# A change to a kernel

A Trainium2 kernel in raw Bass. Each change is traced through the code before it is run; then its result is given, and at the end why.

## The inputs

From the reference program:

~~~python
kernel_name = 'mk_conv_preact_d4_conv_nchw2048_r4_1588b6'
~~~

The reference program's inputs, by name, type and shape:

~~~text
x: float32 [4, 512, 16, 32]
L0_conv_gate_w: float32 [8, 512]
L0_conv_w1: float32 [8, 1024, 512]
L0_conv_w2: float32 [8, 512, 1024]
L0_conv_w3: float32 [8, 1024, 512]
L1_conv_w3: float32 [512, 1, 3]
L1_conv_w7: float32 [512, 1, 7]
L1_conv_w15: float32 [512, 1, 15]
L1_conv_w_mix: float32 [32, 96]
L2_conv_w3: float32 [512, 1, 3]
L2_conv_w7: float32 [512, 1, 7]
L2_conv_w15: float32 [512, 1, 15]
L2_conv_w_mix: float32 [32, 96]
L3_conv_w3: float32 [512, 1, 3]
L3_conv_w7: float32 [512, 1, 7]
L3_conv_w15: float32 [512, 1, 15]
L3_conv_w_mix: float32 [32, 96]
~~~

## The kernel

This version passes the check below. Parts that the changes do not touch are left out, as marked.

~~~python
import concourse.bass as bass
from concourse import mybir
from contextlib import ExitStack
P = 128
BATCH, SEQ, D, F, E = 4, 512, 512, 1024, 8
QUARTERS = SEQ // P
TILES = BATCH * QUARTERS
TOKENS = BATCH * SEQ
TOP_K = 2
KD = D // P
KF = F // P
GROUP = SEQ // 32
# ... lines 13 to 20 stand in the diff
SCALES = (3, 7, 15)
GROUPS = D // HD
COLS = SEQ
SPAN = GROUP_LANES
SPANS = COLS // SPAN
GROUP_SIZE = GROUP * D
PAIR = 2
LEAD = 4
SCALE_AT = (0, (SCALES[0] + 8) * HD, (SCALES[0] + SCALES[1] + 16) * HD)
LAGS = (sum(SCALES) + 8 * len(SCALES)) * HD
CHUNKS_PER_LAYER = GROUPS * HD // P
CHUNKS = 2 * (E - 1)
FILTERS_FREE = 32
def windows(s):
    return (SCALES[s] + 1) // QUARTERS + 1
# ... lines 36 to 59 left out
PIECE_OF = {(j, pair): max(i for i, (group, part) in enumerate(PIECES) if group == j and same_batches(part, pair))
            for j in range(GROUPS) for pair in (0, 1, None)}
def last_use(l, i):
    j, pair = PIECES[i]
    return max(n for n, (layer, h, part) in enumerate(TASKS)
# ... lines 65 to 68 left out
for _i, (_l, _h) in enumerate(HEAD_SEQUENCE):
# ... lines 70 to 75 left out
    RING_AFTER.append(max((_n + 1 for _n, (_layer, _head, _) in enumerate(TASKS)
                           if _old and (_layer, _head) == HEAD_SEQUENCE[_old[-1]]), default=None))
    RING_COUNT.append((_l + 1) * QUARTERS * len(head_runs(_h)))
BANKS = 5
SCALED = 2
SQUARES = 5
SQUARE_AT = {h: n for hs in ((11, 12, 13, 14, 15), (6, 7, 8, 9, 10), (0, 1, 2, 3, 4), (5,)) for n, h in enumerate(hs)}
# ... lines 83 to 92 left out
STORES = ((7, 11, 16, range(BATCH)), (12, 6, 11, range(BATCH)), (18, 0, 6, range(PAIR)),
          (18, 0, 3, range(PAIR, BATCH)), (21, 3, 6, range(PAIR, BATCH)))
# ... lines 95 to 100 left out
        def sb(name, shape):
            return ctx.enter_context(nc.sbuf_tensor(name, shape, f32))
# ... lines 103 to 107 left out
def wait_apart(eng, semaphore, value, counter):
    eng.wait_ge(semaphore, value)
    eng.sem_inc(counter, 1)
def experts_part(nc, x, gate_wT, w13T, w2T, acc, ident, group_mean, taps, mixT, filters, filters_out):
    f32, f32r, i32, u32 = mybir.dt.float32, mybir.dt.float32r, mybir.dt.int32, mybir.dt.uint32
    ALU, ACT, AX = mybir.AluOpType, mybir.ActivationFunctionType, mybir.AxisListType
    x_rows = x.rearrange("b (p q) h w -> b p q (h w)", q=QUARTERS)
    x_by_row = x.rearrange("b t h w -> (b t) (h w)")
    with ExitStack() as ctx:
        def sb(name, shape, dt=f32):
            return ctx.enter_context(nc.sbuf_tensor(name, shape, dt))
        def ps(name, shape):
            return ctx.enter_context(nc.psum_tensor(name, shape, f32))
        def sem(name):
            return ctx.enter_context(nc.semaphore(name))
        w13_raw = sb("w13_raw", [P, KD, 2, F])
        w13_hi = sb("w13_hi", [P, KD, 2, F], f32r)
        w13_lo = sb("w13_lo", [P, KD, 2, F], f32r)
        w2_raw = sb("w2_raw", [P, KF, D])
        w2_hi = sb("w2_hi", [P, KF, D], f32r)
        w2_lo = sb("w2_lo", [P, KF, D], f32r)
        rows = sb("rows", [P, TILES, D])
        block_row = sb("block_row", [P, D])
        logits_T = block_row[0:E, :]
        xT_hi = sb("xT_hi", [P, KD, P], f32r)
        xT_lo = sb("xT_lo", [P, KD, P], f32r)
# ... lines 134 to 138 left out
        from_row = sb("from_row", [P, COLUMNS], i32)
        to_row = sb("to_row", [P, 1 + COLUMNS], i32)
        row_value = sb("row_value", [P, VALUES, 1 + COLUMNS])
        fetch = sb("fetch", [P, 1], i32)
        put = sb("put", [P, 1], i32)
        gate_sb = sb("gate_sb", [P, KD, E])
        early_w2 = w2_raw[:, :, :].rearrange("p k n -> p (k n)")
        late_rows = rows[:, :, :].rearrange("p i n -> p (i n)")
        filter_sb = late_rows[:, 0:4 * LAGS].rearrange("p (i s n) -> p i s n", i=2, s=2)
        taps_sb = late_rows[:, 4 * LAGS:4 * LAGS + CHUNKS * sum(SCALES)].rearrange("p (c k) -> p c k", c=CHUNKS)
# ... lines 149 to 160 stand in the diff
        bn = sb("bn", [P, BATCH, QUARTERS, 6])
        mv = sb("mv", [P, BATCH, 2])
        gmv = sb("gmv", [P, BATCH, 2])
        dev = sb("dev", [P, BATCH, 2])
        rstd = sb("rstd", [P, BATCH, 4])
        ids = sb("ids", [P, TILES])
        pad_id = sb("pad_id", [P, 1])
        rev = sb("rev", [P, E])
        thresholds = sb("thresholds", [P, TILES])
        eq, score, pick1, pick2, lg2, mask, slot = (
            hidden[:, n * P:(n + 1) * P].rearrange("p (i e) -> p i e", e=E) for n in range(7))
        both_picks, both_slots = (hidden[:, n * P:(n + 2) * P].rearrange("p (j i e) -> p j i e", j=TOP_K, e=E) for n in (2, 0))
        restart, totals, running = (
            silu[:, n * P:(n + 1) * P].rearrange("p (e i) -> p e i", i=TILES) for n in range(3))
        from_here, ones, slot_row = (silu[:, n * P:(n + 1) * P] for n in range(3, 6))
        best = silu[:, 6 * P:7 * P].rearrange("p (n i) -> p n i", n=8)
        over = silu[:, 7 * P:8 * P].rearrange("p (e n) -> p e n", e=E)
        nblocks = sb("nblocks", [P, 4, E])
        slot_id = sb("slot_id", [P, TOP_K, TILES], i32)
        slot_low = sb("slot_low", [P, TOP_K, TILES])
        slot_base = sb("slot_base", [P, TOP_K, TILES])
        block_row_at = sb("block_row_at", [P, COLUMNS])
        pick_weight = sb("pick_weight", [P, TOP_K, TILES])
# ... lines 184 to 187 left out
        hT_ps = ps("hT_ps", [P, KF, P])
        y_ps = ps("y_ps", [P, 512])
        def logits_bank(b):
            return up_ps[:, 0, :] if b == BATCH - 1 else y_ps
        gate_banks = [gate_ps[:, n, :] for n in range(2)] + [
            hT_ps[:, n * 4:n * 4 + 4, :].rearrange("p k n -> p (k n)") for n in range(2)]
        x_in = [sem(f"x_in{b}") for b in range(BATCH)]
# ... lines 195 to 206 left out
        gate_done = sem("gate_done")
        logits_T_ok = sem("logits_T_ok")
        logits = sem("logits")
        ranks = sem("ranks")
        mask_ready = sem("mask_ready")
        gap_ready = sem("gap_ready")
        exped = sem("exped")
# ... lines 214 to 221 stand in the diff
        put_ok = sem("put_ok")
        row_ok = sem("row_ok")
        w13_in = [sem(f"w13_in{k}") for k in range(KD)]
        w2_in = [sem(f"w2_in{k}") for k in range(2)]
        w13_hi_ok = sem("w13_hi_ok")
        w13_ok = sem("w13_ok")
        w2_hi_ok = sem("w2_hi_ok")
# ... lines 229 to 241 left out
        values_ok = sem("values_ok")
# ... lines 243 to 259 left out
        def last_block_of(eng, e):
            return eng.value_load(table[0:1, bass.ds(e, 1)], min_val=0, max_val=MAX_BLOCKS - 1)
        def all_blocks(eng, new_expert, body, after_first):
            def one_expert(e, first):
                if not isinstance(e, int):
                    new_expert(e, first)
                body(e, first, True)
                after_first(e, first)
                last = last_block_of(eng, e)
                with eng.If(last > first):
                    with eng.Fori(first + 1, last + 1) as g:
                        body(e, g, False)
            one_expert(0, 0)
            with eng.Fori(1, E) as e:
                one_expert(e, last_block_of(eng, e - 1) + 1)
        @block.sync
        def _(sp):
            for b in range(BATCH):
                sp.dma_start(rows[:, b * QUARTERS:(b + 1) * QUARTERS, 0:D], x_rows[b]).then_inc(x_in[b], 16)
            for k in range(KD):
                load_w13(sp, 0, k)
            sp.wait_ge(values_done, 1)
# ... lines 282 to 285 left out
            with sp.Fori(1, E) as e:
                for k in range(KD):
                    sp.wait_ge(w13_ok, (e - 1) * KD + k + 1)
# ... lines 289 to 291 left out
                for half in range(2):
                    sp.wait_ge(w2_ok, (e - 1) * 2 + half + 1)
                    sp.wait_ge(w13_in[KD - 2 + half], 16 * (e + 1))
# ... lines 295 to 300 left out
        def _(pool):
            steps = [0]
            def step(ins):
                steps[0] += 1
                ins.then_inc(pool_step, 1)
                pool.wait_ge(pool_step, steps[0])
# ... lines 307 to 323 left out
            step(nc.gpsimd.iota(pad_id[:, :], pattern=[[0, 1]], base=TOKENS + 1, channel_multiplier=1,
                                allow_small_or_imprecise_dtypes=True))
            step(nc.gpsimd.iota(ids[:, :].rearrange("p (b q) -> p b q", q=QUARTERS),
                                pattern=[[SEQ, BATCH], [1, QUARTERS]], base=1, channel_multiplier=QUARTERS,
                                allow_small_or_imprecise_dtypes=True))
            step(nc.gpsimd.iota(block_row_at[:, :], pattern=[[P, COLUMNS]], base=0, channel_multiplier=0,
# ... lines 330 to 332 left out
            step(nc.gpsimd.iota(thresholds[:, :], pattern=[[P, TILES]], base=0, channel_multiplier=0,
# ... lines 334 to 339 left out
            pool.wait_ge(w13_in[KD - 1], 16)
# ... lines 341 to 343 left out
            def fetch_rows(g):
                at = slice(g, g + 1) if isinstance(g, int) else bass.ds(g, 1)
                nc.gpsimd.tensor_copy(fetch[:, :], from_row[:, at]).then_inc(fetch_ok, 1)
# ... lines 347 to 350 left out
            def add_block(g):
                nc.gpsimd.tensor_copy(put[:, :], to_row[:, bass.ds(g + 1, 1)]).then_inc(put_ok, 1)
                wait_apart(pool, put_ok, g + 1, passed)
                wait_apart(pool, y_ok, g + 1 + FREE, passed)
                pool.indirect_dma_start(
                    out=acc[:, :], out_offset=bass.IndirectOffsetOnAxis(put[:, 0:1].bitcast(u32), 0),
                    in_=y_row[:, :], in_offset=None, compute_op=ALU.add).then_inc(added, 16)
                wait_apart(pool, added, 16 * (g + 1), y_free)
            pool.wait_ge(route_ok, 1)
# ... lines 360 to 367 stand in the diff
                if isinstance(g, int):
                    return
                pool.wait_ge(xT_done, g + 1)
                fetch_rows(g + 1)
                with pool.If(g > 1):
                    add_block(g - 2)
            all_blocks(pool, lambda e, g: None, body, lambda e, g: None)
# ... lines 375 to 379 left out
        def _(act):
            act.sem_inc(y_ok, FREE)
            act.dma_start(gate_sb[:, :, :], gate_wT).then_inc(gate_in, 16)
            def root(b):
                act.wait_ge(rooted, 2 * b + 1)
                nc.scalar.activation(rstd[:, b, 1:2], rstd[:, b, 0:1], ACT.Sqrt).then_inc(rooted, 1)
            def copy_gate_xT(b):
                if b >= 2:
                    act.wait_ge(gate_done, b - 1)
                for k in range(KD):
                    act.wait_ge(gxT_ps, KD * b + k + 1)
# ... lines 391 to 396 left out
            for b in range(BATCH):
# ... lines 398 to 401 left out
            copy_logits_T(BATCH - 1)
            act.wait_ge(gap_ready, 1)
            nc.scalar.activation(best[:, 3, :], best[:, 2, :], ACT.Exp).then_inc(exped, 1)
            def split_w13(e, g0):
                for k in range(KD):
                    act.wait_ge(w13_in[k], 16 * (e + 1))
                    if not isinstance(e, int):
                        act.wait_ge(up_done, g0 * KD + (k + 1 - KD))
                    nc.scalar.activation(w13_hi[:, k], w13_raw[:, k], ACT.Copy).then_inc(w13_hi_ok, 1)
            def split_w2(e, g0):
                if not isinstance(e, int):
                    act.wait_ge(down_done, g0 + FREE)
                for half in range(2):
                    act.wait_ge(w2_in[half], 16 * (e + 1))
                    k = slice(half * KF // 2, (half + 1) * KF // 2)
                    nc.scalar.activation(w2_hi[:, k], w2_raw[:, k], ACT.Copy).then_inc(w2_hi_ok, 1)
            def after_first(e, g0):
                split_w2(e, g0)
                if not isinstance(e, int):
# ... lines 421 to 426 left out
            def hT_high(g):
                act.wait_ge(hT_done, g + 1)
                act.wait_ge(down_done, g + FREE)
                nc.scalar.activation(hT_hi[:, :, :], hT_ps[:, :, :], ACT.Copy).then_inc(hT_hi_ok, 1)
            def weigh_y(g):
                act.wait_ge(down_done, g + 1 + FREE)
                act.wait_ge(y_free, g + FREE)
                nc.scalar.activation(y_row[:, :], y_ps[:, :], ACT.Copy,
                                     scale=row_value[:, 2, bass.ds(g + 1, 1)]).then_inc(y_ok, 1)
            def body(e, g, first):
                if not isinstance(g, int):
                    with act.If(g > 1):
                        weigh_y(g - 2)
                    hT_high(g - 1)
                act.wait_ge(up_done, KD * (g + 1))
                if not isinstance(g, int):
# ... lines 443 to 451 stand in the diff
            weigh_y(g - 1)
            hT_high(g)
            weigh_y(g)
        @block.vector
        def _(dve):
            steps = [0]
            def step(ins):
                steps[0] += 1
                ins.then_inc(d_step, 1)
                dve.wait_ge(d_step, steps[0])
            def flush():
                dve.wait_ge(d_step, steps[0])
            def count(ins):
                steps[0] += 1
                ins.then_inc(d_step, 1)
            def lane_statistics(b):
                dve.wait_ge(x_in[b], 16)
                for q in range(QUARTERS):
                    count(nc.vector.bn_stats(bn[:, b, q, :], rows[:, b * QUARTERS + q, 0:D]))
                flush()
                nc.vector.bn_aggr(mv[:, b, :], bn[:, b, :, :].rearrange("p q s -> p (q s)")).then_inc(averaged, 1)
            def deviation(b):
                dve.wait_ge(stat_ps, 2 * b + 1)
                step(nc.vector.tensor_copy(gmv[:, b, :], up_ps[:, 0, 2 * b:2 * b + 2]))
                step(nc.vector.tensor_scalar(dev[:, b, 0:1], mv[:, b, 0:1], gmv[:, b, 0:1], None, ALU.subtract))
                nc.vector.tensor_tensor(dev[:, b, 1:2], dev[:, b, 0:1], dev[:, b, 0:1], ALU.mult).then_inc(centred, 1)
            def variance(b):
                dve.wait_ge(stat_ps, 2 * b + 2)
                nc.vector.tensor_scalar(rstd[:, b, 0:1], up_ps[:, 1, b:b + 1], gmv[:, b, 1:2], EPS, ALU.add, ALU.add).then_inc(rooted, 1)
            def normalise(b):
                dve.wait_ge(rooted, 2 * b + 2)
                step(nc.vector.reciprocal(rstd[:, b, 2:3], rstd[:, b, 1:2]))
                r = rows[:, b * QUARTERS:(b + 1) * QUARTERS, 0:D]
                nc.vector.tensor_scalar(r, r, gmv[:, b, 0:1], rstd[:, b, 2:3], ALU.subtract, ALU.mult).then_inc(normed, 1)
            dve.sem_inc(filters_out, FILTERS_FREE)
            for b in range(BATCH):
                lane_statistics(b)
# ... lines 489 to 494 stand in the diff
                step(nc.vector.tensor_reduce(best[:, top, t], source[:, t], axis=AX.X, op=ALU.max))
                step(nc.vector.tensor_tensor(eq[:, t, :], source[:, t], best[:, top, t, None].to_broadcast(bc), ALU.is_equal))
                step(nc.vector.tensor_tensor(score[:, t, :], eq[:, t, :], rev[:, None, :].to_broadcast(bc), ALU.mult))
                step(nc.vector.tensor_reduce(best[:, which, t], score[:, t, :], axis=AX.X, op=ALU.max))
                step(nc.vector.tensor_tensor(onehot[:, t], score[:, t, :], best[:, which, t, None].to_broadcast(bc), ALU.is_equal))
            for first_batch, end_batch in ((0, BATCH - 1), (BATCH - 1, BATCH)):
                dve.wait_ge(logits, end_batch)
                t = slice(first_batch * QUARTERS, end_batch * QUARTERS)
                lg = logits_bank(first_batch)[:, 0:TILES * E].rearrange("p (i e) -> p i e", e=E)
                pick(lg, 0, 6, pick1, t)
                step(nc.vector.scalar_tensor_tensor(lg2[:, t, :], pick1[:, t, :], LOW, lg[:, t], ALU.mult, ALU.add))
                pick(lg2, 1, 7, pick2, t)
                nc.vector.tensor_tensor(mask[:, t, :], pick1[:, t, :], pick2[:, t, :], ALU.add).then_inc(mask_ready, 1)
            nc.vector.tensor_tensor(best[:, 2, :], best[:, 1, :], best[:, 0, :], ALU.subtract).then_inc(gap_ready, 1)
            dve.wait_ge(exped, 1)
# ... lines 510 to 516 stand in the diff
                                              restart[:, :, :].rearrange("p e i -> p (e i)"),
                                              totals[:, :, :].rearrange("p e i -> p (e i)"), 0.0, ALU.mult, ALU.add))
            step(nc.vector.tensor_tensor(over[:, :, :], running[:, :, TILES - 1:TILES].to_broadcast([P, E, TILES]),
                                         thresholds[:, None, :].to_broadcast([P, E, TILES]), ALU.is_gt))
            step(nc.vector.tensor_reduce(nblocks[:, 0, :], over[:, :, :], axis=AX.X, op=ALU.add))
            step(nc.vector.tensor_tensor_scan(nblocks[:, 1, :], ones[:, 0:E], nblocks[:, 0, :], 0.0, ALU.mult, ALU.add))
            step(nc.vector.tensor_tensor(nblocks[:, 2, :], nblocks[:, 1, :], nblocks[:, 0, :], ALU.subtract))
            nc.vector.tensor_scalar(table[0:1, 0:E], nblocks[0:1, 1, :], 1.0, None, ALU.subtract).then_inc(table_ready, 1)
            step(nc.vector.tensor_scalar(nblocks[:, 3, :], nblocks[:, 2, :], float(P), None, ALU.mult))
            step(nc.vector.tensor_tensor(running[:, :, :], running[:, :, :], nblocks[:, 3, :, None].to_broadcast([P, E, TILES]), ALU.add))
            step(nc.vector.tensor_tensor(slot[:, :, :], running[:, :, :].rearrange("p e i -> p i e"),
                                         hT_ps[:, 0, :].rearrange("p (i e) -> p i e", e=E), ALU.subtract))
            step(nc.vector.tensor_tensor(both_slots, slot[:, None, :, :].to_broadcast([P, TOP_K, TILES, E]), both_picks, ALU.mult))
            step(nc.vector.tensor_reduce(best[:, 6:8, :], both_slots, axis=AX.X, op=ALU.add))
            step(nc.vector.tensor_copy(slot_id[:, :, :], best[:, 6:8, :]))
            step(nc.vector.tensor_scalar(slot_id[:, :, :], slot_id[:, :, :], P - 1, None, ALU.bitwise_and))
            step(nc.vector.tensor_copy(slot_low[:, :, :], slot_id[:, :, :]))
            step(nc.vector.tensor_tensor(slot_base[:, :, :], best[:, 6:8, :], slot_low[:, :, :], ALU.subtract))
            wide = [P, TILES, COLUMNS]
            for j in range(TOP_K):
                count(nc.vector.tensor_tensor(at_block[:, j], block_row_at[:, None, :].to_broadcast(wide),
                                              slot_base[:, j, :, None].to_broadcast(wide), ALU.is_equal))
                nc.vector.tensor_tensor(place[:, j], slot_row[:, None, :].to_broadcast([P, TILES, P]),
                                        slot_low[:, j, :, None].to_broadcast([P, TILES, P]), ALU.is_equal).then_inc(place_ok, 1)
# ... lines 541 to 566 stand in the diff
                nc.vector.tensor_scalar(block_row[:, :], block_row[:, :], row_value[:, 0, at], row_value[:, 1, at],
                                        ALU.subtract, ALU.mult).then_inc(row_ok, 1)
            def split_w13(e, g0, chunks=range(KD)):
                for k in chunks:
                    dve.wait_ge(w13_hi_ok, KD * e + (k + 1))
                    nc.vector.tensor_tensor(w13_lo[:, k], w13_raw[:, k], w13_hi[:, k].bitcast(f32),
                                            ALU.subtract).then_inc(w13_ok, 1)
            def split_w2(e, g0):
                for half in range(2):
                    dve.wait_ge(w2_hi_ok, 2 * e + (half + 1))
                    k = slice(half * KF // 2, (half + 1) * KF // 2)
                    nc.vector.tensor_tensor(w2_lo[:, k], w2_raw[:, k], w2_hi[:, k].bitcast(f32),
                                            ALU.subtract).then_inc(w2_ok, 1)
            def after_first(e, g0):
                split_w2(e, g0)
                if isinstance(e, int):
# ... lines 583 to 586 left out
                for i in range(2):
                    c = bass.ds(e * 2 + (i - 2), 1)
                    tap = 0
                    for s, k in enumerate(SCALES):
                        at = SCALE_AT[s] + (QUARTERS - 1) * HD
                        last = nc.vector.tensor_tensor(
                            filter_sb[:, i, 1, at:at + k * HD].rearrange("p (k d) -> p k d", d=HD),
                            taps_sb[:, c, tap:tap + k].rearrange("p o k -> p (o k)")[:, :, None].to_broadcast([P, k, HD]),
                            mix_sb[:, c, s, :].to_broadcast([P, k, HD]), ALU.mult)
                        tap += k
                    last.then_inc(product_ok, 1)
                for i in range(2):
                    dve.wait_ge(filter_hi_ok, e * 2 + (i - 1))
                    nc.vector.tensor_tensor(filter_sb[:, i, 1].bitcast(f32r), filter_sb[:, i, 1], filter_sb[:, i, 0],
                                            ALU.subtract).then_inc(filter_ok, 1)
            def xT_low(g):
                dve.wait_ge(xT_hi_ok, g + 1)
                nc.vector.tensor_tensor(xT_lo[:, :, :].rearrange("p a n -> p (a n)"), xT_ps[:, :],
                                        xT_hi[:, :, :].rearrange("p a n -> p (a n)").bitcast(f32), ALU.subtract).then_inc(xT_ok, 1)
            def hT_low(g):
                dve.wait_ge(hT_hi_ok, g + 1)
                nc.vector.tensor_tensor(hT_lo[:, :, :], hT_ps[:, :, :], hT_hi[:, :, :].bitcast(f32),
                                        ALU.subtract).then_inc(hT_ok, 1)
# ... lines 610 to 616 stand in the diff
                nc.vector.tensor_tensor(hidden[:, :].rearrange("p (a n) -> p a n", a=2),
# ... lines 618 to 628 stand in the diff
            pe.sem_inc(down_done, FREE)
            pe.wait_ge(pool_step, 5)
            def group_means(b):
                pe.wait_ge(averaged, b + 1)
                nc.tensor.matmul(up_ps[:, 0, 2 * b:2 * b + 2], group_mean[:, :], mv[:, b, :], start=True, stop=True).then_inc(stat_ps, 1)
            def group_deviation(b):
                pe.wait_ge(centred, b + 1)
                nc.tensor.matmul(up_ps[:, 1, b:b + 1], group_mean[:, :], dev[:, b, 1:2], start=True, stop=True).then_inc(stat_ps, 1)
            def transpose_batch(b):
                pe.wait_ge(normed, b + 1)
                for k in range(KD):
                    if b:
                        pe.wait_ge(gxT_sb, KD * (b - 1) + k + 1)
                    for q in range(QUARTERS):
                        last = nc.tensor.transpose(gate_banks[k][:, q * P:(q + 1) * P],
                                                   rows[:, b * QUARTERS + q, k * P:(k + 1) * P], ident[:, :])
                    last.then_inc(gxT_ps, 1)
            def gate_product(b, chunks):
                if b and 0 in chunks:
                    pe.wait_ge(logits_T_ok, b)
                for k in chunks:
                    pe.wait_ge(gxT_sb, KD * b + k + 1)
                    last = nc.tensor.matmul(xT_ps[0:E, :], gate_sb[:, k, :], gate_xT[:, b % 2, k, :],
                                            start=(k == 0), stop=(k == KD - 1))
                if KD - 1 in chunks:
                    last.then_inc(gate_done, 1)
            def transpose_logits(b):
                pe.wait_ge(logits_T_ok, b + 1)
                for q in range(QUARTERS):
                    i = b * QUARTERS + q
                    last = nc.tensor.transpose(logits_bank(b)[:, i * E:(i + 1) * E], logits_T[:, q * P:(q + 1) * P], ident[0:E, 0:E])
                last.then_inc(logits, 1)
# ... lines 661 to 663 left out
            for b in range(BATCH):
# ... lines 665 to 668 left out
                if b + 1 < BATCH:
                    group_means(b + 1)
                gate_product(b, [1])
                if b + 1 < BATCH:
                    group_deviation(b + 1)
                gate_product(b, range(2, KD))
            transpose_logits(BATCH - 1)
            pe.wait_ge(mask_ready, 2)
            pe.wait_ge(consts, 1)
            pe.wait_ge(pool_step, 7)
            nc.tensor.matmul(hT_ps[:, 0, :], from_here, mask[:, :, :].rearrange("p i e -> p (i e)"), start=True, stop=True).then_inc(ranks, 1)
            nc.tensor.matmul(hT_ps[:, 4, :], ones, mask[:, :, :].rearrange("p i e -> p (i e)"), start=True, stop=True).then_inc(ranks, 1)
            def find_rows(j):
                pe.wait_ge(place_ok, j + 1)
                pe.wait_ge(id_block_ok, j + 1)
                for i in range(TILES):
# ... lines 685 to 695 stand in the diff
                pe.wait_ge(row_ok, g + 1)
                for k in range(KD):
                    last = nc.tensor.transpose(xT_ps[:, k * P:(k + 1) * P], block_row[:, k * P:(k + 1) * P], ident[:, :])
                last.then_inc(xT_done, 1)
            def down(g, w2_count):
                pe.wait_ge(y_ok, g + FREE)
                pe.wait_ge(w2_ok, w2_count)
                pe.wait_ge(hT_hi_ok, g + 1)
                for k in range(KF):
                    for b in (w2_hi, w2_lo):
                        nc.tensor.matmul(y_ps[:, :], hT_hi[:, k, :], b[:, k, :], start=(k == 0 and b is w2_hi), stop=False)
                pe.wait_ge(hT_ok, g + 1)
                for k in range(KF):
                    last = nc.tensor.matmul(y_ps[:, :], hT_lo[:, k, :], w2_hi[:, k, :], start=False, stop=(k == KF - 1))
                last.then_inc(down_done, 1)
            def body(e, g, first):
                pe.wait_ge(xT_ok, g + 1)
                for k in range(KD):
                    pe.wait_ge(w13_ok, KD * e + (k + 1))
                    for a, b in ((xT_hi, w13_hi), (xT_hi, w13_lo), (xT_lo, w13_hi)):
                        for t, o in ((0, gate_ps), (1, up_ps)):
                            for n in range(2):
                                last = nc.tensor.matmul(o[:, n, :], a[:, k, :], b[:, k, t, n * 512:(n + 1) * 512],
                                                        start=(k == 0 and a is xT_hi and b is w13_hi),
# ... lines 720 to 725 stand in the diff
                for k in range(KF):
                    last = nc.tensor.transpose(hT_ps[:, k, :], hidden[:, k * P:(k + 1) * P], ident[:, :])
                last.then_inc(hT_done, 1)
# ... lines 729 to 736 stand in the diff
def conv_part(nc, acc, out, filters, filters_out, ident, group_mean):
    f32, f32r = mybir.dt.float32, mybir.dt.float32r
    ALU, ACT, AX = mybir.AluOpType, mybir.ActivationFunctionType, mybir.AxisListType
    acc_rows = acc[0:TOKENS, :].rearrange("(b p q) n -> b p q n", p=P, q=QUARTERS)
    out_rows = out.rearrange("b (p q) h w -> b p q (h w)", q=QUARTERS)
    filter_rows = filters.rearrange("r j s n -> r (j s) n")
    with ExitStack() as ctx:
        def sb(name, shape, dt=f32):
            return ctx.enter_context(nc.sbuf_tensor(name, shape, dt))
        def ps(name, shape):
            return ctx.enter_context(nc.psum_tensor(name, shape, f32))
        def sem(name):
            return ctx.enter_context(nc.semaphore(name))
        rowed = sb("rowed", [P, BATCH, QUARTERS, D])
        stream = sb("stream", [P, GROUPS, COLS])
        split = sb("split", [P, GROUPS, 2, BATCH, LEAD + P], f32r)
# ... lines 753 to 760 left out
        rstd = sb("rstd_c", [P, SPANS])
        whole = sb("whole", [P, P])
        bn = sb("bn_c", [P, PAIR, QUARTERS, 6])
        lane = sb("lane", [P, PAIR, 2])
        lane_group = sb("lane_group", [P, BATCH, 2])
# ... lines 766 to 769 left out
        lane_rstd = sb("lane_rstd", [P, BATCH])
# ... lines 771 to 773 left out
        rows_in = [sem(f"rows_in{b}") for b in range(BATCH)]
# ... lines 775 to 802 left out
        def batches(pair):
            return range(BATCH) if pair is None else range(PAIR * pair, PAIR * (pair + 1))
        def over_spans(t, pair):
            n = SPANS if pair is None else SPANS // 2
            return t[:, spans(pair), None].to_broadcast([P, n, SPAN])
# ... lines 808 to 812 left out
        def by_batch(t):
            return t.rearrange("p (b n) -> p b n", n=P)
        @block.sync
        def _(sp):
            def load_rows(b):
                sp.dma_start(rowed[:, b], acc_rows[b]).then_inc(rows_in[b], 16)
            def load_filters(i):
# ... lines 820 to 822 left out
                for s, j0, n, taken in head_runs(h):
                    at, width = (RING_AT[i] + taken) * 2 * P, windows(s) * P
                    for q in range(QUARTERS):
                        begin = SCALE_AT[s] + (QUARTERS - 1 - q) * HD
# ... lines 827 to 837 left out
            for tasks, first, end, bs in STORES:
                sp.wait_ge(placed, tasks)
                for b in bs:
                    sp.dma_start(out_rows[b, :, :, first * HD:end * HD], rowed[:, b, :, first * HD:end * HD]).then_inc(stored, 16)
# ... lines 842 to 848 left out
        def _(act):
# ... lines 850 to 856 left out
            def high(l, i):
# ... lines 858 to 862 left out
                nc.scalar.activation(split_of(j, 0, pair), by_batch(scaled[n % SCALED][:, columns(pair)]), ACT.Copy).then_inc(high_ok, 1)
# ... lines 864 to 872 left out
            def place(n):
# ... lines 874 to 876 left out
                for b in batches(pair):
                    last = nc.scalar.activation(rowed[:, b, :, h * HD:(h + 1) * HD],
                                                turn_ps[k % 2][:, b * P:(b + 1) * P].rearrange("p (q d) -> p q d", d=HD),
                                                ACT.Identity, bias=lane_group[:, b, 0:1])
                last.then_inc(placed, 1)
# ... lines 882 to 909 left out
            for n in range((LAYERS - 1) * LAYER_TASKS, LAYERS * LAYER_TASKS):
                place(n)
        @block.vector
        def _(dve):
            def lane_steps(pair):
                at = LANE_STEPS * pair
                for b in range(PAIR):
                    dve.wait_ge(rows_in[PAIR * pair + b], 16)
                    for q in range(QUARTERS):
                        nc.vector.bn_stats(bn[:, b, q, :], rowed[:, PAIR * pair + b, q, :]).then_inc(lane_step, 1)
                dve.wait_ge(lane_step, at + PAIR * QUARTERS)
# ... lines 921 to 925 left out
                dve.wait_ge(lane_step, at + PAIR * QUARTERS + PAIR + 1)
                nc.vector.tensor_tensor(lane_dev[:, :], lane[:, :, 0], group[:, :, 0], ALU.subtract).then_inc(lane_step, 1)
                dve.wait_ge(lane_step, at + PAIR * QUARTERS + PAIR + 2)
                nc.vector.tensor_tensor(lane_dev2[:, :], lane_dev[:, :], lane_dev[:, :], ALU.mult).then_inc(lane_step, 1)
                for b in range(PAIR):
                    at = (PAIR * pair + b) * P
                    nc.vector.tensor_scalar(stream[:, :, at:at + P].rearrange("p j (q d) -> p j q d", d=HD),
                                            rowed[:, PAIR * pair + b].rearrange("p q (j d) -> p j q d", d=HD),
                                            group[:, b, 0:1], None, ALU.subtract).then_inc(first_ok, 1)
                dve.wait_ge(lane_stat, 2 * pair + 2)
                nc.vector.scalar_tensor_tensor(lane_var[:, :], stat_ps[:, 1, 0, 0:PAIR], EPS, group[:, :, 1], ALU.add, ALU.add).then_inc(lane_step, 1)
                dve.wait_ge(lane_root, pair + 1)
                nc.vector.reciprocal(lane_rstd[:, PAIR * pair:PAIR * (pair + 1)], lane_std[:, :]).then_inc(lane_step, 1)
            def take_spread(pair):
                dve.wait_ge(spread, pair + 1)
                nc.vector.tensor_copy(rstd[:, spans(pair)], stat_ps[:, 0, 1, spans(pair)]).then_inc(stat_step, 1)
                dve.wait_ge(stat_step, pair + 1)
            def norm_first(i):
# ... lines 944 to 948 left out
                nc.vector.tensor_tensor(by_span(scaled[i % SCALED][:, columns(pair)]), by_span(stream[:, j, columns(pair)]),
                                        over_spans(rstd, pair), ALU.mult).then_inc(normed, 1)
            def norm(l, i):
# ... lines 952 to 957 left out
                nc.vector.tensor_tensor(t, x, over_spans(mean, pair), ALU.subtract).then_inc(centred, 1)
                dve.wait_ge(centred, n - len(PIECES) + 1)
                nc.vector.tensor_tensor(t, t, over_spans(rstd, pair), ALU.mult).then_inc(normed, 1)
            def low(l, i):
# ... lines 962 to 966 left out
                nc.vector.tensor_tensor(split_of(j, 1, pair), by_batch(scaled[n % SCALED][:, columns(pair)]),
                                        split_of(j, 0, pair).bitcast(f32), ALU.subtract).then_inc(low_ok, 1)
            def add(n):
# ... lines 970 to 974 left out
                nc.vector.tensor_tensor(x, x, head_ps[n % BANKS][:, columns(pair)], ALU.add).then_inc(summed, 1)
            def reduce(r, last_task, heads, pair):
# ... lines 977 to 980 left out
                nc.vector.tensor_reduce(into[:, 0, spans(pair)],
                                        stream[:, heads.start:heads.stop, columns(pair)].rearrange("p n (g f) -> p g n f", f=SPAN),
                                        axis=AX.XY, op=ALU.add).then_inc(reduced, 1)
                dve.wait_ge(squared, last_task + 1)
                first = SQUARE_AT[heads.start]
                nc.vector.tensor_reduce(into[:, 1, spans(pair)],
                                        squares[:, first:first + len(heads), columns(pair)].rearrange("p n (g f) -> p g n f", f=SPAN),
                                        axis=AX.XY, op=ALU.add).then_inc(reduced, 1)
            def stats_begin(l, pair):
# ... lines 990 to 994 left out
                nc.vector.tensor_tensor(msq[:, g], mean[:, g], mean[:, g], ALU.mult).then_inc(stat_step, 1)
                dve.wait_ge(stat_step, at + 2)
                nc.vector.tensor_tensor(var[:, g], stat_ps[:, 0, 1, g], msq[:, g], ALU.subtract).then_inc(stat_step, 1)
                dve.wait_ge(stat_step, at + 3)
                nc.vector.tensor_scalar(var[:, g], var[:, g], 0.0, EPS, ALU.max, ALU.add).then_inc(stat_step, 1)
            def stats_end(l, pair):
# ... lines 1001 to 1003 left out
                nc.vector.reciprocal(rstd[:, g], std[:, g]).then_inc(stat_step, 1)
# ... lines 1005 to 1015 left out
            for i in range(HALVES, len(PIECES)):
# ... lines 1017 to 1019 left out
                if i == PIECE_OF[12, None]:
                    for k in range(EARLY):
                        add(k)
            for l in range(1, LAYERS):
                base = (l - 1) * LAYER_TASKS
                part = PARTS * (l - 1)
                for k in range(EARLY, TAIL):
                    add(base + k)
                    for r, (end, heads, pair) in enumerate(REDUCTIONS):
                        if end == k:
                            reduce(part + r, base + k, heads, pair)
                add(base + TAIL)
                add(base + TAIL + 1)
                reduce(part + 3, base + TAIL + 1, range(3, 5), 0)
                add(base + TAIL + 2)
                reduce(part + 4, base + TAIL + 2, range(5, 6), 0)
                add(base + TAIL + 3)
# ... lines 1037 to 1041 left out
                add(base + TAIL + 4)
# ... lines 1043 to 1046 left out
                add(base + TAIL + 5)
# ... lines 1048 to 1057 left out
                for i in range(6, len(PIECES)):
# ... lines 1059 to 1061 left out
                    if i == PIECE_OF[12, None]:
                        for k in range(EARLY):
                            add(base + LAYER_TASKS + k)
# ... lines 1065 to 1068 left out
        def _(pe):
# ... lines 1070 to 1082 left out
            def turn(i):
# ... lines 1084 to 1086 left out
                pe.wait_ge(first_ok, BATCH if pair is None else PAIR * (pair + 1))
                for b in batches(pair):
                    last = nc.tensor.transpose(turn_ps[i % 2][:, b * P:(b + 1) * P], stream[:, j, b * P:(b + 1) * P], ident[:, :])
                last.then_inc(turned, 1)
            def unturn(n):
# ... lines 1092 to 1096 left out
                for b in batches(pair):
                    last = nc.tensor.transpose(turn_ps[k % 2][:, b * P:(b + 1) * P], stream[:, h, b * P:(b + 1) * P], ident[:, :])
                last.then_inc(unturned, 1)
# ... lines 1100 to 1109 left out
            def head(n):
# ... lines 1111 to 1116 left out
                place = head_ps[n % BANKS][:, columns(pair)].rearrange("p (b n) -> p b n", n=P)
                at = RING_AT[i]
                units = head_units(h)
                for u, (s, j) in enumerate(units):
# ... lines 1121 to 1123 left out
                    for a in range(windows(s)):
# ... lines 1125 to 1133 left out
                        last = nc.tensor.matmul(place, kernel_hi, x_lo, start=False, stop=(u == len(units) - 1 and a == windows(s) - 1))
                    at += windows(s)
                last.then_inc(head_done, 1)
# ... lines 1137 to 1177 left out
def kernel(**inputs):
# ... lines 1179 to 1188 left out
    for l in range(LAYERS):
        mix = a[f"L{l + 1}_conv_w_mix"]
        for j in range(GROUPS):
            c, lanes = l * CHUNKS_PER_LAYER + j // 4, slice(j % 4, P, P // HD)
# ... lines 1193 to 1204 left out
~~~

## The check

Each version is built for the chip and then run in the instruction-level simulator with its race detector on. The run must end, and the outputs must be finite and agree with the reference within bounds. A version can fail by a data race, a semaphore race, a deadlock, NaN or inf, wrong values, a read of memory that it has not written, or a refusal by the build. The simulator fills memory that was never written with NaN and refuses most reads of bytes that still belong to an earlier tile. The race detector takes semaphore waits and drains, with what follows from them, as order. Queue order serves between TensorE's matmuls and transposes, except in the row-tile case below; on another engine it does not order a compute instruction's write after an earlier compute instruction's read, whatever the distance. It also counts as data races, when nothing orders them, two engines on one PSUM bank and 32-partition quadrant, reads included; two matmuls from different row tiles of one tiling mode into one bank and quadrant; and two Pool instructions in which different Q7 cores both read or both write the same 16 partitions, the cores being counted from each operand's start partition. A wait on an engine's compute instruction covers its earlier compute instructions. Most reads of SBUF or PSUM bytes last written under another tensor's name are refused, padding included.

## Change 1, to the kernel above

~~~diff
--- before.py
+++ after.py
@@ -13,8 +13,10 @@
 GROUP_LANES = GROUP // QUARTERS
 EPS = 1e-5
 MAX_BLOCKS = (TOP_K * TOKENS + E * (P - 1)) // P
-COLUMNS = MAX_BLOCKS + 2
+COLUMNS = MAX_BLOCKS + 3
 VALUES = 3
+LANES = 4
+PARTS_OF_WEIGHT = 2
 LOW = -3.0e38
 FREE = 1
 LAYERS, HEADS, HD = 3, 16, 32
@@ -149,12 +151,16 @@
         mix_at = 4 * LAGS + CHUNKS * sum(SCALES)
         mix_sb = late_rows[:, mix_at:mix_at + CHUNKS * 3 * HD].rearrange("p (c s d) -> p c s d", c=CHUNKS, s=3)
         gate_xT = early_w2.rearrange("p (s k n) -> p s k n", s=2, k=KD)
-        place = early_w2.rearrange("p (j i s) -> p j i s", j=TOP_K, s=P)
-        early_rows = rows[:, :, :].rearrange("p i n -> p (i n)")
-        at_block, id_block = (early_rows[:, n * TOP_K * TILES * COLUMNS:(n + 1) * TOP_K * TILES * COLUMNS]
-                              .rearrange("p (j i c) -> p j i c", j=TOP_K, i=TILES) for n in range(2))
-        value_block = early_rows[:, 2 * TOP_K * TILES * COLUMNS:(2 + VALUES) * TOP_K * TILES * COLUMNS].rearrange(
-            "p (j i v c) -> p j i v c", j=TOP_K, i=TILES, v=VALUES)
+        place = w2_hi[:, :, :].rearrange("p k n -> p (k n)").rearrange("p (j i s) -> p j i s", j=TOP_K, s=P)
+        id_block = w2_lo[:, :, :].rearrange("p k n -> p (k n)")[:, 0:TOP_K * TILES * COLUMNS].rearrange(
+            "p (j i c) -> p j i c", j=TOP_K, i=TILES)
+        at_block = early_w2[:, 0:TOP_K * TILES * COLUMNS].rearrange("p (j i c) -> p j i c", j=TOP_K, i=TILES)
+        lane_block = w13_lo[:, 1:KD].rearrange("p k t n -> p (k t n)")[:, 0:LANES * TOP_K * TILES * COLUMNS].rearrange(
+            "p (j i v c) -> p j i v c", j=TOP_K, i=TILES, v=LANES)
+        weight_block = w2_lo[:, :, :].rearrange("p k n -> p (k n)")[:, TOP_K * TILES * COLUMNS:(1 + PARTS_OF_WEIGHT) * TOP_K * TILES * COLUMNS].rearrange(
+            "p (j i v c) -> p j i v c", j=TOP_K, i=TILES, v=PARTS_OF_WEIGHT)
+        lane_part = sb("lane_part", [P, LANES, BATCH], f32r)
+        weight_part = sb("weight_part", [P, PARTS_OF_WEIGHT, TOP_K, TILES], f32r)
         pad_row = y_row[:, :]
         row_id = sb("row_id", [P, COLUMNS])
         no_row = sb("no_row", [P, COLUMNS])
@@ -214,8 +220,10 @@
         table_ready = sem("table_ready")
         place_ok = sem("place_ok")
         id_block_ok = sem("id_block_ok")
-        value_block_ok = sem("value_block_ok")
+        lane_block_ok = sem("lane_block_ok")
+        weight_block_ok = sem("weight_block_ok")
         ids_done = sem("ids_done")
+        lanes_done = sem("lanes_done")
         values_done = sem("values_done")
         route_ok = sem("route_ok")
         fetch_ok = sem("fetch_ok")
@@ -360,8 +368,8 @@
             fetch_rows(0)
             pool.wait_ge(xT_done, 1)
             fetch_rows(1)
+            pool.wait_ge(values_ok, 1)
             nc.gpsimd.memset(filter_sb, 0.0).then_inc(filter_zero, 1)
-            pool.wait_ge(values_ok, 1)
             pool.wait_ge(acc_ready, 32)
             pool.sem_inc(y_free, FREE)
             def body(e, g, first):
@@ -443,9 +451,10 @@
                     act.wait_ge(hidden_ok, g)
                 nc.scalar.activation(silu[:, :].rearrange("p (a n) -> p a n", a=2), gate_ps[:, :, :], ACT.Silu).then_inc(silu_ok, 1)
                 xT_high(g + 1)
+                if isinstance(g, int):
+                    act.wait_ge(values_ok, 1)
             act.wait_ge(table_ready, 1)
             split_w13(0, 0)
-            act.wait_ge(values_ok, 1)
             xT_high(0)
             all_blocks(act, split_w13, body, after_first)
             g = last_block_of(act, E - 1)
@@ -489,6 +498,9 @@
                 deviation(b)
                 variance(b)
                 normalise(b)
+            for v, of in enumerate((gmv[:, :, 0], rstd[:, :, 2])):
+                step(nc.vector.tensor_copy(lane_part[:, 2 * v], of))
+                count(nc.vector.tensor_tensor(lane_part[:, 2 * v + 1], of, lane_part[:, 2 * v].bitcast(f32), ALU.subtract))
             dve.wait_ge(consts, 2)
             def pick(source, top, which, onehot, t):
                 bc = [P, t.stop - t.start, E]
@@ -510,7 +522,9 @@
             step(nc.vector.tensor_scalar(best[:, 4, :], best[:, 3, :], 1.0, None, ALU.add))
             step(nc.vector.reciprocal(best[:, 5, :], best[:, 4, :]))
             step(nc.vector.tensor_tensor(pick_weight[:, 1, :], best[:, 3, :], best[:, 5, :], ALU.mult))
-            count(nc.vector.tensor_copy(pick_weight[:, 0, :], best[:, 5, :]))
+            step(nc.vector.tensor_copy(pick_weight[:, 0, :], best[:, 5, :]))
+            step(nc.vector.tensor_copy(weight_part[:, 0], pick_weight[:, :, :]))
+            count(nc.vector.tensor_tensor(weight_part[:, 1], pick_weight[:, :, :], weight_part[:, 0].bitcast(f32), ALU.subtract))
             dve.wait_ge(ranks, 2)
             step(nc.vector.tensor_copy(totals[:, :, :], hT_ps[:, 4, :].rearrange("p (i e) -> p e i", e=E)))
             step(nc.vector.tensor_tensor_scan(running[:, :, :].rearrange("p e i -> p (e i)"),
@@ -541,26 +555,38 @@
                 flush()
                 nc.vector.tensor_tensor(id_block[:, j], at_block[:, j], ids[:, :, None].to_broadcast(wide),
                                         ALU.mult).then_inc(id_block_ok, 1)
-            by_batch = [P, BATCH, QUARTERS, COLUMNS]
-            for j in range(TOP_K):
-                for v, of in enumerate((gmv[:, :, 0], rstd[:, :, 2])):
+            def expand_lanes(j):
+                by_batch = [P, BATCH, QUARTERS, COLUMNS]
+                for v in range(LANES):
                     nc.vector.tensor_tensor(
-                        value_block[:, j, :, v, :].rearrange("p (b q) c -> p b q c", q=QUARTERS),
+                        lane_block[:, j, :, v, :].rearrange("p (b q) c -> p b q c", q=QUARTERS),
                         at_block[:, j].rearrange("p (b q) c -> p b q c", q=QUARTERS),
-                        of[:, :, None, None].to_broadcast(by_batch), ALU.mult).then_inc(value_block_ok, 1)
-                nc.vector.tensor_tensor(value_block[:, j, :, 2, :], at_block[:, j],
-                                        pick_weight[:, j, :, None].to_broadcast(wide), ALU.mult).then_inc(value_block_ok, 1)
-            dve.wait_ge(ids_done, 1)
-            step(nc.vector.tensor_copy(row_id[:, :], hT_ps[:, 1, 0:COLUMNS]))
-            step(nc.vector.tensor_scalar(from_row[:, :], row_id[:, :], -1.0, 0.0, ALU.add, ALU.max))
-            dve.sem_inc(route_ok, 1)
-            step(nc.vector.tensor_scalar(no_row[:, :], row_id[:, :], 0.0, None, ALU.is_equal))
-            step(nc.vector.tensor_scalar(no_row[:, :], no_row[:, :], pad_id[:, :], None, ALU.mult))
-            step(nc.vector.scalar_tensor_tensor(to_row[:, 1:1 + COLUMNS], row_id[:, :], -1.0, no_row[:, :], ALU.add, ALU.add))
-            dve.wait_ge(values_done, 1)
-            nc.vector.tensor_copy(row_value[:, :, 1:1 + COLUMNS],
-                                  hT_ps[:, 5, 0:VALUES * COLUMNS].rearrange("p (v c) -> p v c", v=VALUES)).then_inc(values_ok, 1)
-            dve.wait_ge(values_ok, 1)
+                        lane_part[:, v, :, None, None].bitcast(f32).to_broadcast(by_batch), ALU.mult).then_inc(lane_block_ok, 1)
+            def expand_weights():
+                for j in range(TOP_K):
+                    for v in range(PARTS_OF_WEIGHT):
+                        nc.vector.tensor_tensor(weight_block[:, j, :, v, :], at_block[:, j],
+                                                weight_part[:, v, j, :, None].bitcast(f32).to_broadcast(wide),
+                                                ALU.mult).then_inc(weight_block_ok, 1)
+            def take_ids():
+                dve.wait_ge(ids_done, 1)
+                step(nc.vector.tensor_copy(row_id[:, :], hT_ps[:, 1, 0:COLUMNS]))
+                step(nc.vector.tensor_scalar(from_row[:, :], row_id[:, :], -1.0, 0.0, ALU.add, ALU.max))
+                dve.sem_inc(route_ok, 1)
+            def take_targets():
+                step(nc.vector.tensor_scalar(no_row[:, :], row_id[:, :], 0.0, None, ALU.is_equal))
+                step(nc.vector.tensor_scalar(no_row[:, :], no_row[:, :], pad_id[:, :], None, ALU.mult))
+                count(nc.vector.scalar_tensor_tensor(to_row[:, 1:1 + COLUMNS], row_id[:, :], -1.0, no_row[:, :], ALU.add, ALU.add))
+            def take_lanes():
+                dve.wait_ge(lanes_done, 1)
+                lanes = hT_ps[:, 5:7, :].rearrange("p k n -> p (k n)")[:, 0:LANES * COLUMNS].rearrange("p (v h c) -> p h v c", v=2, h=2)
+                step(nc.vector.tensor_copy(row_value[:, 0:2, 1:1 + COLUMNS], lanes[:, 0]))
+                step(nc.vector.tensor_tensor(row_value[:, 0:2, 1:1 + COLUMNS], row_value[:, 0:2, 1:1 + COLUMNS], lanes[:, 1], ALU.add))
+            def take_weights():
+                dve.wait_ge(values_done, 1)
+                step(nc.vector.tensor_copy(row_value[:, 2, 1:1 + COLUMNS], y_ps[:, 0:COLUMNS]))
+                nc.vector.tensor_tensor(row_value[:, 2, 1:1 + COLUMNS], row_value[:, 2, 1:1 + COLUMNS],
+                                        y_ps[:, COLUMNS:2 * COLUMNS], ALU.add).then_inc(values_ok, 1)
             def normalise_rows(g):
                 at = slice(g + 1, g + 2) if isinstance(g, int) else bass.ds(g + 1, 1)
                 dve.wait_ge(row_in, 16 * (g + 1))
@@ -610,7 +636,8 @@
             def body(e, g, first):
                 if not isinstance(g, int):
                     hT_low(g - 1)
-                normalise_rows(g + 1)
+                if isinstance(g, int) or not first:
+                    normalise_rows(g + 1)
                 dve.wait_ge(silu_ok, g + 1)
                 if not isinstance(g, int):
                     dve.wait_ge(hT_done, g)
@@ -618,11 +645,24 @@
                                         silu[:, :].rearrange("p (a n) -> p a n", a=2), up_ps[:, :, :],
                                         ALU.mult).then_inc(hidden_ok, 1)
                 xT_low(g + 1)
-            split_w13(0, 0, range(KD // 2))
+                if isinstance(g, int):
+                    take_weights()
+            def new_expert(e, g0):
+                split_w13(e, g0, range(KD // 2))
+                normalise_rows(g0 + 1)
+                split_w13(e, g0, range(KD // 2, KD))
+            expand_lanes(0)
+            take_ids()
+            expand_lanes(1)
+            split_w13(0, 0, [0])
+            take_lanes()
             normalise_rows(0)
+            split_w13(0, 0, [1])
             xT_low(0)
-            split_w13(0, 0, range(KD // 2, KD))
-            all_blocks(dve, split_w13, body, after_first)
+            split_w13(0, 0, range(2, KD))
+            expand_weights()
+            take_targets()
+            all_blocks(dve, new_expert, body, after_first)
             hT_low(last_block_of(dve, E - 1))
         @block.tensor
         def _(pe):
@@ -685,11 +725,18 @@
                     last = nc.tensor.matmul(hT_ps[:, 1, 0:COLUMNS], place[:, j, i, :], id_block[:, j, i, :],
                                             start=(j == 0 and i == 0), stop=(j == TOP_K - 1 and i == TILES - 1))
                 return last
-            def find_values(j):
-                pe.wait_ge(value_block_ok, VALUES * (j + 1))
+            def find_lanes(j):
+                pe.wait_ge(lane_block_ok, LANES * (j + 1))
                 for i in range(TILES):
-                    last = nc.tensor.matmul(hT_ps[:, 5, 0:VALUES * COLUMNS], place[:, j, i, :],
-                                            value_block[:, j, i].rearrange("p v c -> p (v c)"),
+                    last = nc.tensor.matmul(hT_ps[:, 5:7, :].rearrange("p k n -> p (k n)")[:, 0:LANES * COLUMNS], place[:, j, i, :],
+                                            lane_block[:, j, i].rearrange("p v c -> p (v c)"),
+                                            start=(j == 0 and i == 0), stop=(j == TOP_K - 1 and i == TILES - 1))
+                return last
+            def find_weights(j):
+                pe.wait_ge(weight_block_ok, PARTS_OF_WEIGHT * (j + 1))
+                for i in range(TILES):
+                    last = nc.tensor.matmul(y_ps[:, 0:PARTS_OF_WEIGHT * COLUMNS], place[:, j, i, :],
+                                            weight_block[:, j, i].rearrange("p v c -> p (v c)"),
                                             start=(j == 0 and i == 0), stop=(j == TOP_K - 1 and i == TILES - 1))
                 return last
             def next_rows(g):
@@ -720,6 +767,9 @@
                                                         stop=(k == KD - 1 and a is xT_lo))
                     last.then_inc(up_done, 1)
                 next_rows(g + 1)
+                if isinstance(g, int):
+                    find_weights(0)
+                    find_weights(1).then_inc(values_done, 1)
                 if not isinstance(g, int):
                     down(g - 1, 2 * e if first else 2 * e + 2)
                 pe.wait_ge(hidden_ok, g + 1)
@@ -729,8 +779,8 @@
             pe.wait_ge(table_ready, 1)
             find_rows(0)
             find_rows(1).then_inc(ids_done, 1)
-            find_values(0)
-            find_values(1).then_inc(values_done, 1)
+            find_lanes(0)
+            find_lanes(1).then_inc(lanes_done, 1)
             next_rows(0)
             all_blocks(pe, lambda e, g: None, body, lambda e, g: None)
             down(last_block_of(pe, E - 1), 2 * E)
~~~

### Trace

1. Hunks in order.
 - Constants: `COLUMNS` goes from 41 to 42 (MAX_BLOCKS = 5112 // 128 = 39). `LANES = 4` and `PARTS_OF_WEIGHT = 2` are new.
 - Buffers: `place` moves to w2_hi, `id_block` and `weight_block` to w2_lo, `at_block` to w2_raw, `lane_block` to w13_lo chunks 1..3. New: `lane_part`, `weight_part`.
 - Semaphores: `lane_block_ok`, `weight_block_ok`, `lanes_done`.
 - Pool: the `values_ok` wait now precedes the `filter_sb` memset.
 - ACT: the `values_ok` wait moves to the end of block 0's body.
 - DVE: hi/lo splits of mean, rstd and weight; `expand_*` and `take_*` helpers; `normalise_rows(g0 + 1)` moves into `new_expert`; weights are taken in body(0).
 - PE: `find_lanes` into hT_ps[:, 5:7], `find_weights` into y_ps during body(0).

2. Sizes. `place` is 2·16·128 = 4096 elements, exactly w2_hi's 8·512. `id_block` is 2·16·42 = 1344, and `weight_block` spans 1344..4032 of 4096. `lane_block` is 4·1344 = 5376, against 3·2·1024 = 6144. `at_block` is 1344 of 4096. All fit.
 PSUM: lanes take 4·42 = 168 columns starting at k = 5 (column 128 of hT_ps's second bank), ending at 296 < 512. Weights take 84 columns of one y_ps bank. Each matmul stays in one bank.

3. SBUF total. w13 is 3·32768 = 98304 and w2 is 3·16384 = 49152. rows is 32768, block_row 2048, xT 4096, gate_sb 128. hidden, silu, hT_hi, hT_lo and y_row (some declared in left-out lines, sizes from use) come to about 18432. That makes 204928. Small tables and the constants add about 4 KB, giving about 209000 against about 208 KiB. The change adds 64 + 256 bytes and about 32 for the extra column. It fits, though some declarations are left out.

4. Dtypes. Is each matmul now f32r on both sides? `place`, `id_block`, `lane_block` and `weight_block` are views of f32r tensors, written by DVE under those names. Widths 42, 168 and 84 are even. `lane_part` and `weight_part` are read through `.bitcast(f32)`, the form already used on w2_hi. The other input, `at_block`, is f32.
 Are the ids exact? `ids` runs to 1 + 3·512 + 127·4 + 3 = 2048, and the largest odd value, 2047, needs 11 significant bits. The Trainium skill does not state f32r's width. The kernel's own hi/lo scheme uses two parts for a 24-bit value, so about 12 bits each, and 11 bits fit. Each slot sum has at most one nonzero term.

5. Lane order. Columns are v·42 + c with v = 0 mean hi, 1 mean lo, 2 rstd hi, 3 rstd lo. `"p (v h c) -> p h v c"` gives `lanes[:, 0]` = (mean hi, rstd hi) and `lanes[:, 1]` = the lows. Their sum lands in `row_value[:, 0:2, 1:43]`. The indices agree. Each DVE instruction has a single PSUM tensor input, which the Trainium skill's PSUM page requires.

6. w13_lo reuse. `split_w13(0, 0, [0])` writes chunk 0, outside `lane_block`. `split_w13(0, 0, [1])` overwrites lane data. Have PE's reads ended? `take_lanes` waits `lanes_done >= 1`, incremented by the last matmul of `find_lanes(1)`. That matmul follows `lane_block_ok >= 8`, so DVE's own writes are also ordered. Closed.

7. w2 reuse.
 - w2_raw: SP waits `values_done` ahead of left-out lines that presumably load w2. `at_block` is last read by `expand_weights`, whose fourth increment PE waits for (`PARTS_OF_WEIGHT * 2 = 4`) before `values_done`.
 - w2_hi: ACT's `split_w2(0)` follows `act.wait_ge(values_ok, 1)` in body(0), and `values_ok` follows `values_done`.
 - w2_lo: DVE's `split_w2` follows `take_weights`, which waits `values_done`.
 - gate_xT shares w2_raw with `at_block`; DVE has waited `logits >= 4`, which comes after every gate product.
 All closed.

8. silu scratch. ACT formerly waited `values_ok` before the first Silu write over `slot_row`, `best` and `running`. What protects them now? ACT waits `up_done >= 4`; PE has waited `w13_ok >= 4`. The fourth `w13_ok` is on a DVE instruction issued after every read of those views. What DVE does later, `expand_weights` and `take_targets`, reads `at_block`, `weight_part`, `row_id`, `no_row` and `pad_id`, none in silu. PE's reads of `from_here` and `ones` precede up_done. Closed.

9. PSUM sharing.
 - `take_ids` reads hT_ps's first bank while PE writes lanes in the second: different banks.
 - `find_lanes` starts after `lane_block_ok`, later than the stepped read of hT_ps[:, 4].
 - hT_ps transposes in body(0) wait `hidden_ok >= 1`, after `take_lanes`.
 - y_ps: the pick reads end before `mask_ready >= 2`, which PE waited for. The next PE writer is `down(0, ...)`. Its `y_ok >= 1` is met at once by `FREE`, so could it overtake `take_weights`? It also waits `w2_ok >= 2` (2·1 if block 1 is first, 2·0 + 2 otherwise). DVE gives those in `after_first`, behind the reads of y_ps. Closed.

10. Deadlock in block 0.
 - DVE: expand_lanes(0), ids_done (place_ok and id_block_ok already 2), expand_lanes(1), w13_hi_ok 1 (ACT needs only table_ready and w13_in), lanes_done, row_in 16 (Pool has route_ok), w13_hi_ok 2, then xT_low(0), whose xT_hi_ok ACT now gives without values_ok. Then the splits of chunks 2 and 3, expand_weights and take_targets.
 - PE body(0): xT_ok 1, w13_ok 1..4, next_rows(1) on row_ok 2 from DVE body(0), weight_block_ok 4 already there, values_done.
 - DVE body(0): row_in 32 from Pool's fetch_rows(1), which sits before Pool's values_ok wait; silu_ok 1; hidden; xT_low(1); then values_done.
 - ACT gives xT_hi_ok 2 before its own values_ok wait. SP's w2 load is needed only by split_w2(0). No cycle.

11. Later experts. `new_expert(e, g0)` does two chunks, then `normalise_rows(g0 + 1)`, and the body skips it when `first` and g is not an int, so it runs once per block. Trip e = 1, g0 = 1: row_in >= 48 needs Pool's fetch_rows(2), which waits xT_done 2, given in PE body(0). Pool's add_block(g - 2) is skipped at g = 1. In a middle trip, Pool reaches g0 after add_block(g0 - 3), whose y_ok came from ACT body g0 - 1, before ACT's split for e. hT_low(g0 - 1) still follows in the body. For the last block 38, normalise_rows(39) reads column 40 of 43.

12. New small reads. `lane_part` highs are stepped; the lows are counted and covered by later steps. gmv and rstd[:, :, 2] are written for all four batches by `deviation` and `normalise`. `pick_weight[:, 0]` is now stepped before being read whole. `to_row` is written before the `values_ok` increment that Pool waits for. `row_value[:, 2]` reaches ACT through the same semaphore. The filter memset now follows values_ok and nothing new lives in rows; the unseen loads of taps target other columns.

13. Weighing. Every moved buffer has a completion wait between its last scratch read and its reuse, and the block-0 waits unwind. The riskiest access is y_ps carrying the weights next to `down(0)`, closed by `pe.wait_ge(w2_ok, w2_count)`; next is `place` in w2_hi, closed by ACT's `values_ok` wait. Residual risk lies in the f32r width and the unseen lines. The forecast is a pass.

Verdict before the run: it passes the check (chance of passing: 85 in 100).

### Result

The version passed the check. It also gave the right result on a Trainium2 chip.

## Why change 1 passed

A near version deadlocked:

~~~text
DeadlockException: Deadlock detected!
simulate(): machine quiescent with 18 timeline(s) still parked — deadlock:
  core 0 I-1514: parked on SemWait { wait: SyncWait { sync_type: semaphore, id: 149, ant_name: Some("xT_ok"), wait_mode: sem_ge_imm, wait_value: Some(1), wait_reg: None }, receive_overhead_ns: 12 }
  core 0 I-213: parked on SemWait { wait: SyncWait { sync_type: semaphore, id: 158, ant_name: Some("values_ok"), wait_mode: sem_ge_imm, wait_value: Some(1), wait_reg: None }, receive_overhead_ns: 35 }
[cut]
~~~

From that version to this one:

~~~diff
--- before.py
+++ after.py
@@ -452,7 +452,8 @@
                 nc.scalar.activation(silu[:, :].rearrange("p (a n) -> p a n", a=2), gate_ps[:, :, :], ACT.Silu).then_inc(silu_ok, 1)
                 xT_high(g + 1)
+                if isinstance(g, int):
+                    act.wait_ge(values_ok, 1)
             act.wait_ge(table_ready, 1)
             split_w13(0, 0)
-            act.wait_ge(values_ok, 1)
             xT_high(0)
             all_blocks(act, split_w13, body, after_first)
~~~

The change moves the `values_ok` increment to `take_weights()`, inside DVE's block 0 body and therefore after `xT_low(0)`. The most fragile point is where ACT waits for it. ACT waits for it before `split_w2` overwrites w2_hi, which now holds `place`, but it must do so only after it has given `xT_hi_ok`. The line that does this is `act.wait_ge(values_ok, 1)` under `if isinstance(g, int):`, after `xT_high(g + 1)`.

The near version kept that wait ahead of `xT_high(0)`. The cycle was then:
- ACT waits for `values_ok`.
- DVE's `xT_low(0)` waits for `xT_hi_ok >= 1`, which only `xT_high(0)` gives.
- PE's `pe.wait_ge(xT_ok, g + 1)` at block 0 waits for DVE, so `find_weights` and `values_done` never come.
- `take_weights()` is never reached.

The message shows `xT_ok` parked at 1 and `values_ok` parked at 1. I-1514 is likely PE's wait; the message names no engine, and Pool also waits for `values_ok`, so I-213 need not be ACT's.

The deciding rule comes from the code: an in-order queue may not wait for a semaphore whose producer needs a later instruction of that queue. The old place was sound in the passing kernel, because DVE took the values before calling `xT_low(0)`.

The trace in hindsight. The forecast was right. Step 10 decided it: ACT gives `xT_hi_ok` for blocks 0 and 1 before its own `values_ok` wait, and DVE and PE then unwind. Step 7 gives the other half, that the wait still precedes `split_w2(0)`. Recounted: 5112 // 128 = 39, `place` 4096, `weight_block` 1344 to 4032, lanes up to column 296, SBUF subtotal 204928, largest id 2048, `w2_ok >= 2`.

The space total in step 3 used some undisplayed declarations; SP's w2 load in step 7 and the taps loads in step 12 also lay in left-out lines; the f32r width in step 4 was inferred. The pass settles space, races and deadlock for the check. The correct chip result supports the id precision for these inputs.

To carry over. When a change moves a semaphore's increment later in one engine's queue, recheck every wait on it: each must come after whatever the producer needs from the waiting engine, yet still before the overwrite that it guards.
